# Finer scheduling of the FFN matmuls between GRU steps, with the gated product split off and the block order rearranged

A Trainium2 kernel in raw Bass, reviewed for correctness before it was run.

## The reference

~~~python
import numpy as np
import jax
import jax.numpy as jnp
def _softmax(x, axis=-1):
    return jax.nn.softmax(x, axis=axis)
def _gelu(x):
    return jax.nn.gelu(x, approximate=True)
def _silu(x):
    return jax.nn.silu(x)
def _sigmoid(x):
    return jax.nn.sigmoid(x)
def _layernorm(x, axis=-1, eps=1e-05):
    m = jnp.mean(x, axis=axis, keepdims=True)
    v = jnp.var(x, axis=axis, keepdims=True)
    return (x - m) / jnp.sqrt(v + eps)
def _scatter_add(tgt, idx, src, axis=0):
    return tgt.at[idx].add(src)
def _segment_sum(src, seg, n):
    return jax.ops.segment_sum(src, seg, n)
kernel_name = 'mk_adaln_attn_ffn_d1_seqx_r8_0429c1'
def setup_inputs(seed: int=0):
    np.random.seed(seed)
    _w = jnp.asarray
    def _rec_inputs():
        import jax
        import jax.numpy as jnp
        _rk = jax.random.key(seed)
        x = -0.000125 + 0.9999 * jax.random.normal(jax.random.fold_in(_rk, 1), (8, 128, 256), jnp.float32)
        _lenS = 128 - jax.random.randint(jax.random.fold_in(_rk, 7), (8,), 0, max(1, 128 // 4) + 1, jnp.int32)
        _lenS2 = 128 - jax.random.randint(jax.random.fold_in(_rk, 8), (8,), 0, max(1, 128 // 4) + 1, jnp.int32)
        cond_2048 = 7.82532e-05 + 0.0100527 * jax.random.normal(jax.random.fold_in(_rk, 11), (8, 256), jnp.float32)
        return (x, cond_2048)
    x, cond_2048 = _rec_inputs()
    def _L0_cond_setup():
        import jax, jax.numpy as jnp
        import numpy as np
        NUM_BLOCKS = 8
        NUM_LAYERS = 4
        EPS = 1e-06
        key = jax.random.key(seed)
        ks = jax.random.split(key, 6)
        B, S, H = (4, 512, 256)
        inputs = jax.random.normal(ks[0], (B, S, H), dtype=jnp.float32)
        query_vectors = jax.random.normal(ks[1], (NUM_LAYERS, H), dtype=jnp.float32) * 0.01
        lim = float(np.sqrt(6.0 / (H + H)))
        Wk = jax.random.uniform(ks[2], (H, H), minval=-lim, maxval=lim, dtype=jnp.float32)
        Wo = jax.random.uniform(ks[3], (H, H), minval=-lim, maxval=lim, dtype=jnp.float32)
        rms_weight = jnp.ones((H,), dtype=jnp.float32)
        ln_gamma = jnp.ones((H,), dtype=jnp.float32)
        ln_beta = jnp.zeros((H,), dtype=jnp.float32)
        return {'inputs': inputs, 'layer_idx': 1, 'rms_weight': rms_weight, 'query_vectors': query_vectors, 'Wk': Wk, 'Wo': Wo, 'ln_gamma': ln_gamma, 'ln_beta': ln_beta}
    _L0_cond_all = _L0_cond_setup()
    _L0_cond_in = {k: v for k, v in _L0_cond_all.items() if k in ('rms_weight', 'Wk', 'Wo', 'ln_gamma', 'ln_beta')}
    del _L0_cond_all
    def _L0_attn_setup():
        import jax, jax.numpy as jnp
        import numpy as np
        B, T, D = (2, 256, 256)
        H, HD = (16, 128)
        HHD = HD // 2
        SCALE = 1.0 / np.sqrt(HHD).astype(np.float32)
        key = jax.random.key(seed)
        ks = jax.random.split(key, 6)
        s = 1.0 / np.sqrt(D).astype(np.float32)
        return {'x': jax.random.normal(ks[0], (B, T, D), jnp.float32), 'Wq': jax.random.normal(ks[1], (D, H * HD), jnp.float32) * s, 'Wk': jax.random.normal(ks[2], (D, H * HD), jnp.float32) * s, 'Wv': jax.random.normal(ks[3], (D, H * HD), jnp.float32) * s, 'Wo': jax.random.normal(ks[4], (H * HD, D), jnp.float32) * s, 'lambda_init': jnp.full((H,), -0.2, jnp.float32)}
    _L0_attn_all = _L0_attn_setup()
    _L0_attn_in = {k: v for k, v in _L0_attn_all.items() if k in ('Wq', 'Wk', 'Wv', 'Wo', 'lambda_init')}
    del _L0_attn_all
    def _L0_cond2_setup():
        import jax, jax.numpy as jnp
        import numpy as np
        B, T, D = (16, 128, 256)
        key = jax.random.key(seed)
        k0, k1, k2, k3 = jax.random.split(key, 4)
        scale = 1.0 / np.sqrt(D)
        return {'initial_state': jax.random.normal(k0, (B, D), jnp.float32), 'inputs': jax.random.normal(k1, (B, T, D), jnp.float32), 'W_ih': jax.random.normal(k2, (D, 3 * D), jnp.float32) * scale, 'W_hh': jax.random.normal(k3, (D, 3 * D), jnp.float32) * scale, 'b_ih': jnp.zeros((3 * D,), jnp.float32), 'b_hh': jnp.zeros((3 * D,), jnp.float32)}
    _L0_cond2_all = _L0_cond2_setup()
    _L0_cond2_in = {k: v for k, v in _L0_cond2_all.items() if k in ('W_ih', 'W_hh', 'b_ih', 'b_hh')}
    del _L0_cond2_all
    def _L0_ffn_setup():
        import jax, jax.numpy as jnp
        import numpy as np
        BLOCK_SIZE = 32
        HIDDEN_SIZE = 256
        MLP_DIM = 2048
        NVFP4_LUT = jnp.array([0.0, 0.5, 1.0, 1.5, 2.0, 3.0, 4.0, 6.0, 0.0, -0.5, -1.0, -1.5, -2.0, -3.0, -4.0, -6.0], dtype=jnp.float32)
        def dequant_nvfp4(W_packed, scales, block=BLOCK_SIZE):
            N = W_packed.shape[0]
            low = W_packed & 15
            high = W_packed >> 4 & 15
            idx = jnp.stack([low, high], axis=-1).reshape(N, -1)
            vals = NVFP4_LUT[idx]
            K = vals.shape[1]
            vals = vals.reshape(N, K // block, block) * scales[:, :, None]
            return vals.reshape(N, K)
        key = jax.random.key(seed)
        ks = jax.random.split(key, 7)
        x = jax.random.normal(ks[0], (4, 32, HIDDEN_SIZE), dtype=jnp.float32)
        gate_W_packed = jax.random.randint(ks[1], (MLP_DIM, HIDDEN_SIZE // 2), 0, 32, dtype=jnp.int32)
        gate_scales = jax.random.uniform(ks[2], (MLP_DIM, HIDDEN_SIZE // BLOCK_SIZE), dtype=jnp.float32) * 0.1 + 0.001
        up_W_packed = jax.random.randint(ks[3], (MLP_DIM, HIDDEN_SIZE // 2), 0, 32, dtype=jnp.int32)
        up_scales = jax.random.uniform(ks[4], (MLP_DIM, HIDDEN_SIZE // BLOCK_SIZE), dtype=jnp.float32) * 0.1 + 0.001
        down_W_packed = jax.random.randint(ks[5], (HIDDEN_SIZE, MLP_DIM // 2), 0, 32, dtype=jnp.int32)
        down_scales = jax.random.uniform(ks[6], (HIDDEN_SIZE, MLP_DIM // BLOCK_SIZE), dtype=jnp.float32) * 0.1 + 0.001
        return {'x': x, 'gate_W_packed': gate_W_packed, 'gate_scales': gate_scales, 'up_W_packed': up_W_packed, 'up_scales': up_scales, 'down_W_packed': down_W_packed, 'down_scales': down_scales}
    _L0_ffn_all = _L0_ffn_setup()
    _L0_ffn_in = {k: v for k, v in _L0_ffn_all.items() if k in ('gate_W_packed', 'gate_scales', 'up_W_packed', 'up_scales', 'down_W_packed', 'down_scales')}
    del _L0_ffn_all
    return {'x': x, 'cond_2048': cond_2048, 'L0_cond_rms_weight': _L0_cond_in['rms_weight'], 'L0_cond_Wk': _L0_cond_in['Wk'], 'L0_cond_Wo': _L0_cond_in['Wo'], 'L0_cond_ln_gamma': _L0_cond_in['ln_gamma'], 'L0_cond_ln_beta': _L0_cond_in['ln_beta'], 'L0_attn_Wq': _L0_attn_in['Wq'], 'L0_attn_Wk': _L0_attn_in['Wk'], 'L0_attn_Wv': _L0_attn_in['Wv'], 'L0_attn_Wo': _L0_attn_in['Wo'], 'L0_attn_lambda_init': _L0_attn_in['lambda_init'], 'L0_cond2_W_ih': _L0_cond2_in['W_ih'], 'L0_cond2_W_hh': _L0_cond2_in['W_hh'], 'L0_cond2_b_ih': _L0_cond2_in['b_ih'], 'L0_cond2_b_hh': _L0_cond2_in['b_hh'], 'L0_ffn_gate_W_packed': _L0_ffn_in['gate_W_packed'], 'L0_ffn_gate_scales': _L0_ffn_in['gate_scales'], 'L0_ffn_up_W_packed': _L0_ffn_in['up_W_packed'], 'L0_ffn_up_scales': _L0_ffn_in['up_scales'], 'L0_ffn_down_W_packed': _L0_ffn_in['down_W_packed'], 'L0_ffn_down_scales': _L0_ffn_in['down_scales']}
def reference(x, cond_2048, L0_cond_rms_weight, L0_cond_Wk, L0_cond_Wo, L0_cond_ln_gamma, L0_cond_ln_beta, L0_attn_Wq, L0_attn_Wk, L0_attn_Wv, L0_attn_Wo, L0_attn_lambda_init, L0_cond2_W_ih, L0_cond2_W_hh, L0_cond2_b_ih, L0_cond2_b_hh, L0_ffn_gate_W_packed, L0_ffn_gate_scales, L0_ffn_up_W_packed, L0_ffn_up_scales, L0_ffn_down_W_packed, L0_ffn_down_scales):
    import jax
    import jax.numpy as jnp
    def _L0_cond_ref(inputs, layer_idx, rms_weight, query_vectors, Wk, Wo, ln_gamma, ln_beta):
        import jax, jax.numpy as jnp
        import numpy as np
        NUM_BLOCKS = 8
        NUM_LAYERS = 4
        EPS = 1e-06
        B, S, H = inputs.shape
        block_size = max(1, S // NUM_BLOCKS)
        n_blocks = S // block_size
        block_repr = inputs.reshape(B, n_blocks, block_size, H).sum(axis=2)
        keys = jnp.einsum('bnh,kh->bnk', block_repr, Wk)
        rms = jnp.sqrt(jnp.mean(keys * keys, axis=-1, keepdims=True) + EPS)
        keys = keys / rms * rms_weight
        q = query_vectors[layer_idx]
        scores = jnp.einsum('bnh,h->bn', keys, q)
        attn = jax.nn.softmax(scores, axis=-1)
        attended = jnp.einsum('bn,bnh->bh', attn, block_repr)
        attended = jnp.broadcast_to(attended[:, None, :], (B, S, H))
        proj = jnp.einsum('bsh,kh->bsk', attended, Wo)
        x = inputs + proj
        mu = jnp.mean(x, axis=-1, keepdims=True)
        var = jnp.mean((x - mu) ** 2, axis=-1, keepdims=True)
        out = (x - mu) / jnp.sqrt(var + EPS) * ln_gamma + ln_beta
        return out
    def _L0_attn_ref(x, Wq, Wk, Wv, Wo, lambda_init):
        import jax, jax.numpy as jnp
        import numpy as np
        B, T, D = (2, 256, 256)
        H, HD = (16, 128)
        HHD = HD // 2
        SCALE = 1.0 / np.sqrt(HHD).astype(np.float32)
        b, t, d = x.shape
        q = (x @ Wq).reshape(b, t, H, HD).transpose(0, 2, 1, 3)
        k = (x @ Wk).reshape(b, t, H, HD).transpose(0, 2, 1, 3)
        v = (x @ Wv).reshape(b, t, H, HD).transpose(0, 2, 1, 3)
        q1, q2 = (q[..., :HHD], q[..., HHD:])
        k1, k2 = (k[..., :HHD], k[..., HHD:])
        scores1 = jnp.einsum('bhtc,bhsc->bhts', q1, k1) * SCALE
        scores2 = jnp.einsum('bhtc,bhsc->bhts', q2, k2) * SCALE
        causal = jnp.tril(jnp.ones((t, t), bool))
        neg_inf = jnp.float32(-jnp.inf)
        scores1 = jnp.where(causal[None, None], scores1, neg_inf)
        scores2 = jnp.where(causal[None, None], scores2, neg_inf)
        attn1 = jax.nn.softmax(scores1, axis=-1)
        attn2 = jax.nn.softmax(scores2, axis=-1)
        lam = jax.nn.sigmoid(lambda_init)[None, :, None, None]
        diff_attn = attn1 - lam * attn2
        out = jnp.einsum('bhts,bhsd->bhtd', diff_attn, v)
        out = out.transpose(0, 2, 1, 3).reshape(b, t, H * HD)
        return out @ Wo
    def _L0_cond2_ref(initial_state, inputs, W_ih, W_hh, b_ih, b_hh):
        import jax, jax.numpy as jnp
        import numpy as np
        B, T, D = (16, 128, 256)
        def cell(h, x):
            gi = x @ W_ih + b_ih
            gh = h @ W_hh + b_hh
            i_r, i_z, i_n = jnp.split(gi, 3, axis=-1)
            h_r, h_z, h_n = jnp.split(gh, 3, axis=-1)
            r = jax.nn.sigmoid(i_r + h_r)
            z = jax.nn.sigmoid(i_z + h_z)
            n = jnp.tanh(i_n + r * h_n)
            h_new = (1.0 - z) * n + z * h
            return (h_new, h_new)
        xs = jnp.swapaxes(inputs, 0, 1)
        _, hs = jax.lax.scan(cell, initial_state, xs)
        return jnp.swapaxes(hs, 0, 1)
    def _L0_ffn_ref(x, gate_W_packed, gate_scales, up_W_packed, up_scales, down_W_packed, down_scales):
        import jax, jax.numpy as jnp
        import numpy as np
        BLOCK_SIZE = 32
        HIDDEN_SIZE = 256
        MLP_DIM = 2048
        NVFP4_LUT = jnp.array([0.0, 0.5, 1.0, 1.5, 2.0, 3.0, 4.0, 6.0, 0.0, -0.5, -1.0, -1.5, -2.0, -3.0, -4.0, -6.0], dtype=jnp.float32)
        def dequant_nvfp4(W_packed, scales, block=BLOCK_SIZE):
            N = W_packed.shape[0]
            low = W_packed & 15
            high = W_packed >> 4 & 15
            idx = jnp.stack([low, high], axis=-1).reshape(N, -1)
            vals = NVFP4_LUT[idx]
            K = vals.shape[1]
            vals = vals.reshape(N, K // block, block) * scales[:, :, None]
            return vals.reshape(N, K)
        B, S, H = x.shape
        xt = x.reshape(B * S, H)
        Wg = dequant_nvfp4(gate_W_packed, gate_scales)
        Wu = dequant_nvfp4(up_W_packed, up_scales)
        Wd = dequant_nvfp4(down_W_packed, down_scales)
        gate = jnp.einsum('th,nh->tn', xt, Wg)
        up = jnp.einsum('th,nh->tn', xt, Wu)
        gelu = jnp.tanh(0.7978845608028654 * (gate + 0.044715 * gate ** 3)) * gate * 0.5 + gate * 0.5
        inter = gelu * up
        out = jnp.einsum('tn,hn->th', inter, Wd)
        return out.reshape(B, S, H)
    x = x + _L0_attn_ref(_L0_cond_ref(x, 1, L0_cond_rms_weight, cond_2048, L0_cond_Wk, L0_cond_Wo, L0_cond_ln_gamma, L0_cond_ln_beta), L0_attn_Wq, L0_attn_Wk, L0_attn_Wv, L0_attn_Wo, L0_attn_lambda_init)
    x = x + _L0_ffn_ref(_L0_cond2_ref(cond_2048, x, L0_cond2_W_ih, L0_cond2_W_hh, L0_cond2_b_ih, L0_cond2_b_hh), L0_ffn_gate_W_packed, L0_ffn_gate_scales, L0_ffn_up_W_packed, L0_ffn_up_scales, L0_ffn_down_W_packed, L0_ffn_down_scales)
    return x
_drawn_inputs = setup_inputs
def setup_inputs(seed=0):
    import zlib
    import numpy as np
    out = dict(_drawn_inputs(seed))
    spreads = {'L0_cond_rms_weight': (1.0, 0.2),
     'L0_cond_ln_gamma': (1.0, 0.2),
     'L0_cond_ln_beta': (0.0, 0.1),
     'L0_attn_lambda_init': (-0.20000000298023224, 0.6),
     'L0_cond2_b_ih': (0.0, 0.1),
     'L0_cond2_b_hh': (0.0, 0.1)}
    factors = {}
    for name, (base, spread) in spreads.items():
        noise = np.random.default_rng([zlib.crc32(name.encode()), seed]).standard_normal(out[name].shape)
        drawn = base * np.exp(spread * noise) if base else spread * noise
        out[name] = jnp.asarray(drawn.astype(out[name].dtype))
    for name, factor in factors.items():
        out[name] = (out[name] * factor).astype(out[name].dtype)
    return out
~~~

## The kernel before

This version passed the check below.

Parts that the change does not touch are left out, as marked.

~~~python
from contextlib import ExitStack
import numpy as np
import concourse.bass as bass
from concourse import mybir
F32 = mybir.dt.float32
BF16 = mybir.dt.bfloat16
F32R = mybir.dt.float32r
I32 = mybir.dt.int32
ALU = mybir.AluOpType
ACT = mybir.ActivationFunctionType
AX = mybir.AxisListType.X
P = 128
B, T, D = 8, 128, 256
KT = D // P
NBLK = 8
BLK = T // NBLK
H = 16
HD = 128
HHD = HD // 2
SCALE = 1.0 / float(np.sqrt(HHD))
GB = 4
NG = B // GB
UNITS = NG * H
PAIRS = UNITS // 2
W4 = GB * T
MLP = 2048
MT = MLP // P
QB = 32
PK = 3 * P
NQ = 2 * PK // QB
GATES = 3 * D
STEPS = 16
CHUNKS = T // STEPS
QD = 32
NQD = P // QD
FQ = D // NQD
TOK = STEPS * B
NJ = 4
MJ = MT // NJ
BLOCKS = [("last", MJ - 1), ("gate", 0), ("up", 0), ("turn", 0), ("gate", 1), ("in", 0), ("up", 1), ("down", 0),
          ("in", 1), ("gate", 2), ("up", 2), ("down", 1), ("gate", 3), ("up", 3), ("down", 2)]
PIECES = {("in", 0): 2 * KT, ("in", 1): KT, ("turn", 0): 1}
def plan_slots():
    pieces = [(kind, j, i) for kind, j in BLOCKS for i in range(PIECES.get((kind, j), NJ))]
    slots, ends = [[] for _ in range(STEPS)], {}
    for at, (kind, j, i) in enumerate(pieces):
        slot = at * STEPS // len(pieces)
        slots[slot].append((kind, j, i))
        ends[kind, j] = slot
    return slots, ends
SLOTS, ENDS = plan_slots()
SQUARE_AT = [ENDS["gate", j] + 1 for j in range(MJ)]
TANH_AT = [max(SQUARE_AT[j] + 1, ENDS["up", j] + 1) for j in range(MJ)]
GATES_AT = [ENDS["in", i] + 1 for i in range(2)]
FINISH_AT = ENDS["last", MJ - 1] + 1
ROWS_AT = ENDS["turn", 0]
HALF = STEPS // 2
EPS_RMS = 1e-6
EPS_LN = 1e-6
MASKED = -1e30
GELU_A = 0.044715
GELU_C = 0.7978845608028654
def build(nc, x, cond, rms_weight, Wk_c, Wo_c, ln_gamma, ln_beta, Wq, Wk, Wv, Wo, lambda_init,
          W_ih, W_hh, b_ih, b_hh, gate_W, gate_s, up_W, up_s, down_W, down_s, out):
    ctx = ExitStack()
    with ctx:
        def sb(name, shape, dt=F32):
            return ctx.enter_context(nc.sbuf_tensor(name, shape, dt))
        def sem(name):
            return ctx.enter_context(nc.semaphore(name))
        bank = [ctx.enter_context(nc.psum_tensor(f"bank{i}", [P, 512], F32)) for i in range(8)]
        ident = sb("ident", [P, P])
        ident_h = sb("ident_h", [P, P], BF16)
        mask = sb("mask", [P, GB, T], BF16)
        block_of = sb("block_of", [P, NBLK])
        batch_of = sb("batch_of", [B, B, P])
        ones_row = sb("ones_row", [1, P])
        x_at = nc.sbuf_base
        x_xn = sb("x_xn", [P, 2, B, D])
        x_sb, xn = x_xn[:, 0], x_xn[:, 1]
        wk_c = sb("wk_c", [P, KT, D])
        wo_c = sb("wo_c", [P, KT, D])
        wkT_c = sb("wkT_c", [P, KT, D])
        woT_c = sb("woT_c", [P, KT, D])
        gamma = sb("gamma", [P, KT])
        beta = sb("beta", [P, KT])
        rmsw_b = sb("rmsw_b", [B * NBLK, D])
        query_b = sb("query_b", [B * NBLK, D])
        wquery = sb("wquery", [B * NBLK, D])
        blocksT = sb("blocksT", [P, KT, B * NBLK])
        junk64 = sb("junk64", [B * NBLK, D])
# ... lines 92 to 127 left out
        h_hi, h_lo = (nc.alloc_sbuf_tensor_at(name, [P, NG, KT, W4], F32R, offset=x_at + i * 4 * B * D)
                      for i, name in enumerate(("h_hi", "h_lo")))
        qT = sb("qT", [P, W4])
        kT = sb("kT", [P, W4])
# ... lines 132 to 149 left out
        wscaled = sb("wscaled", [P, NQ, QB])
        wguT = sb("wguT", [P, 2 * KT, MLP])
        wdT = sb("wdT", [P, MT, D])
        wih = sb("wih", [P, KT, GATES])
        whh = sb("whh", [P, KT, GATES])
        gate_bias = sb("gate_bias", [P, GATES])
        bias_h = sb("bias_h", [P, 2 * D])
        x_chunk = sb("x_chunk", [P, KT, TOK])
        gates_next = sb("gates_next", [P, NQD, 3 * FQ])
        gates = x_xn.rearrange("p a b d -> p (a b d)").rearrange("p (t f) -> p t f", t=STEPS)
        bias_hn = sb("bias_hn", [P, FQ])
        h_row = sb("h_row", [P, FQ])
        ring = sb("ring", [P, STEPS, KT, QD])
        hchunk = sb("hchunk", [P, KT, TOK])
        r_g = sb("r_g", [P, FQ])
        z_g = sb("z_g", [P, FQ])
# ... lines 166 to 170 left out
        zn = sb("zn", [P, FQ])
        g_sq, g_arg, g_tanh, g_lin = (
            t.rearrange("p n i -> p (n i)")[:, 0:NJ * TOK] for t in (line2, line3, mag, value))
        inter = [qT[:, 0:NJ * TOK], kT[:, 0:NJ * TOK]]
# ... lines 175 to 219 left out
        QB_, KB_, VB_, SB_, TO_, YB_ = 0, 1, 2, (3, 4), 5, (6, 7)
        RN_, Z_, GATE_, UP_, DOWN_, TR_ = 0, 1, (2, 3), (4, 5), 6, 7
# ... lines 222 to 242 left out
        def _(sp):
# ... lines 244 to 294 left out
            def load_gates(c, half):
                if isinstance(c, int) and c == 0:
                    sp.wait_ge(gates_set, 1)
                elif half == 0:
                    sp.wait_ge(preset_z, c * STEPS - HALF)
                else:
                    sp.wait_ge(preset_z, c * STEPS)
                sp.wait_ge(gates_ev, 2 * c + 2)
                rows = slice(half * HALF * B, (half + 1) * HALF * B)
# ... lines 304 to 307 left out
            load_gates(0, 1)
            def store(c, gru, mlp, more, end):
                if end:
                    store_chunk(c - 2)
# ... lines 312 to 314 left out
            def store_chunk(f):
                sp.wait_ge(tr_ev, f + 1)
                sp.dma_start(out[:, bass.ds(f * STEPS, STEPS), :], out_sb[:, :]).then_inc(stored, 16)
            chunks(sp, store)
            store_chunk(CHUNKS - 1)
            sp.wait_ge(stored, 16 * CHUNKS)
        @block.gpsimd
        def _(pool):
# ... lines 323 to 356 left out
            pool.tensor_copy(gates[:, :, 3 * FQ:4 * FQ],
                             bias_hn[:, :].unsqueeze(1).broadcast_to([P, STEPS, FQ])).then_inc(gates_set, 1)
        NCONST = 5
        NGRU = 3 + 2 * NQD
        @block.tensor
        def _(pe):
# ... lines 363 to 393 left out
            pe.matmul(bank[0][:, 0:B * NBLK], ones_row[:, :], row_p.rearrange("a b n -> a (b n)"),
                      start=True, stop=True).then_inc(bcast_mm, 1)
            pe.wait_ge(att_done, 1)
            pe.wait_ge(wcT_ev_a, 1)
# ... lines 398 to 420 left out
            def project(u, g):
                pe.wait_ge(w_lo_done, u + 1)
                for i, (b, done) in enumerate(((QB_, q_mm), (KB_, k_mm))):
                    for k in range(KT):
                        for n, (w_part, h_part) in enumerate(((w_hi, h_hi), (w_hi, h_lo), (w_lo, h_hi))):
                            last = pe.matmul(bank[b][:, :], w_part[:, i, k, :], h_part[:, g, k, :],
                                             start=(k == 0 and n == 0), stop=(k == KT - 1 and n == 2))
                    last.then_inc(done, 1)
            def project_values(p, u, par, g, half):
                if half == 0:
# ... lines 431 to 451 left out
            def project_out(u, start, stop):
                pe.wait_ge(wo_lo_done, u + 1)
                pe.wait_ge(o_ev, u + 1)
                for f in range(KT):
                    for n, (w_part, o_part) in enumerate(((wo_hi, att_hi), (wo_hi, att_lo), (wo_lo, att_hi))):
                        last = pe.matmul(bank[YB_[f]][:, :], w_part[:, f * P:(f + 1) * P], o_part[:, :],
                                         start=(start and n == 0), stop=(stop and n == 2), skip_group_check=True)
                last.then_inc(wo_mm, 1)
            def step(p, u, par, g):
                at = u - g * H if isinstance(u, int) else -1
                pe.wait_ge(q_ev, u + 1)
                pe.wait_ge(k_ev, u + 1)
                if not (isinstance(u, int) and u == 0):
                    pe.wait_ge(exp_done, 2 * u)
                for i in range(2):
                    pe.matmul(bank[SB_[i]][:, :], ident_h[:, :], mask.rearrange("p b s -> p (b s)"),
                              start=True, stop=False, skip_group_check=True)
                for b in range(GB):
                    for i in range(2):
                        rows = slice(i * HHD, (i + 1) * HHD)
                        last = pe.matmul(bank[SB_[i]][:, b * T:(b + 1) * T], qT[rows, b * T:(b + 1) * T],
                                         kT[rows, b * T:(b + 1) * T], start=False, stop=(b == GB - 1),
                                         skip_group_check=True)
                last.then_inc(s_mm, 1)
                if par == 0 and not (isinstance(p, int) and p == 0):
# ... lines 477 to 479 left out
                more = not (isinstance(u, int) and u == UNITS - 1)
                nxt = p + par, u + 1, 1 - par, g + (at == H - 1)
                if more:
                    project(u + 1, g + (at == H - 1))
                if not (isinstance(u, int) and u == 0):
                    if at == 1 and g > 0:
                        pe.wait_ge(y_ev, g)
                    project_out(u - 1, start=(at == 1), stop=(at == 0))
                if more:
                    project_values(*nxt, 0)
                else:
                    keep_warm(QB_, 20)
                if not (isinstance(p, int) and p == 0):
# ... lines 493 to 502 left out
                for b in range(GB):
                    last = pe.matmul(bank[TO_][:, b * T:(b + 1) * T], v[par][:, b, :], diffT[:, b * T:(b + 1) * T],
                                     start=True, stop=True)
                last.then_inc(o_mm, 1)
            project(0, 0)
            for half in range(2):
                project_values(0, 0, 0, 0, half)
            attention(pe, step)
            project_out(UNITS - 1, start=False, stop=True)
            turn_weights(PAIRS - 1)
            pe.wait_ge(gru_in, 16 * NGRU)
            pe.wait_ge(y_ev, NG)
            pe.wait_ge(deq_ev, 2 * PAIRS)
            def gates_in(c, part, i):
                g, k = i // KT, i % KT
                if i == 0:
                    pe.wait_ge(x_chunk_done, c + 1)
                    if part == 1:
                        pe.wait_ge(gates_ev, 2 * c + 1)
                    elif not (isinstance(c, int) and c <= 2):
                        pe.wait_ge(tr_ev, c - 2)
                n0 = (2 * part + g) * D
                last = pe.matmul(bank[TR_][:, g * D:(g + 1) * D], x_chunk[:, k, :], wih[:, k, n0:n0 + D],
                                 start=(k == 0), stop=(k == KT - 1))
                if i == PIECES["in", part] - 1:
                    last.then_inc(gates_mm, 1)
            def recur(t, s):
                w = whh.rearrange("p k (g f) -> p k g f", g=3)
                for b, at, own, preset, done in ((RN_, FQ, slice(0, 3, 2), preset_rn, rn_mm),
                                                 (Z_, 0, slice(1, 2), preset_z, z_mm)):
                    pe.wait_ge(preset, t + 1)
                    n = len(range(3)[own]) * FQ
                    for k in range(KT):
                        for j in range(NQD):
                            last = pe.matmul(bank[b][j * QD:(j + 1) * QD, at:at + n], ring[:, (s - 1) % STEPS, k, :],
                                             w[:, k, own, j * FQ:(j + 1) * FQ], start=False, stop=(k == KT - 1),
                                             skip_group_check=True, tile_position=(0, j * QD))
                    last.then_inc(done, 1)
            def hidden(f, j, n, up):
                if n == 0 and j == 0 and not up:
                    pe.wait_ge(hchunk_done, f + 1)
                if n == 0 and not up and not (isinstance(f, int) and f == 0 and j < 2):
                    pe.wait_ge(inter_done, f * MJ + max(j - 1, 0))
                dst = bank[(UP_ if up else GATE_)[j % 2]]
                m = NJ * j + n
                for k in range(KT):
                    last = pe.matmul(dst[:, n * TOK:(n + 1) * TOK], wguT[:, (KT if up else 0) + k, m * P:(m + 1) * P],
                                     hchunk[:, k, :], start=(k == 0), stop=(k == KT - 1))
                if n == NJ - 1:
                    last.then_inc(up_mm if up else gate_mm, 1)
            def down(f, j, n):
                if n == 0:
                    pe.wait_ge(inter_done, f * MJ + (j + 1))
                    if j == 0 and not (isinstance(f, int) and f == 0):
                        pe.wait_ge(fin_done, f)
                m = NJ * j + n
                for o in range(KT):
                    last = pe.matmul(bank[DOWN_][:, o * TOK:(o + 1) * TOK], wdT[:, m, o * P:(o + 1) * P],
                                     inter[j % 2][:, n * TOK:(n + 1) * TOK], start=(m == 0 and o == 0),
                                     stop=(m == MT - 1), skip_group_check=True)
                if n == NJ - 1:
                    last.then_inc(down_mm, 1)
            def turn_out(f):
                pe.wait_ge(fin_done, f + 1)
                if not (isinstance(f, int) and f >= CHUNKS - 2):
                    pe.wait_ge(gates_ev, 2 * f + 6)
                else:
                    pe.wait_ge(tr_ev, f)
                for o in range(KT):
                    last = pe.transpose(bank[TR_][:, o * P:(o + 1) * P],
                                        fin[:, o, :, :].rearrange("p b t -> p (b t)"), ident[:, :])
                last.then_inc(tr_mm, 1)
            def chunk(c, gru, mlp, more, end):
                f = c - 1
                for s in range(STEPS):
                    if gru:
                        pe.wait_ge(h_ready, c * STEPS + (s + 1))
                        recur(c * STEPS + s, s)
                        if not mlp:
                            keep_warm(DOWN_, 3)
                    for kind, j, n in SLOTS[s]:
                        if kind == "in" and more:
                            gates_in(c + 1, j, n)
                        elif kind == "in" and mlp and gru:
                            keep_warm(UP_[1 - j], 2)
                        if kind in ("gate", "up") and mlp:
                            hidden(f, j, n, kind == "up")
                        if kind == "down" and mlp:
                            down(f, j, n)
                        if kind == "last" and end:
                            down(f - 1, j, n)
                        if kind == "turn" and end:
                            turn_out(f - 1)
            for part in range(2):
                for i in range(PIECES["in", part]):
                    gates_in(0, part, i)
            keep_warm(DOWN_, 20)
            chunks(pe, chunk)
            for n in range(NJ):
                down(CHUNKS - 1, MJ - 1, n)
            turn_out(CHUNKS - 1)
        @block.scalar
        def _(act):
            act.dma_start(wk_c[:, :, :], Wk_c.rearrange("(k p) n -> p k n", p=P)).then_inc(wc_in, 16)
            act.dma_start(wo_c[:, :, :], Wo_c.rearrange("(k p) n -> p k n", p=P)).then_inc(wc_in, 16)
            act.dma_start(rmsw_b[:, :], rms_weight.rearrange("(a n) -> a n", a=1).broadcast_to([B * NBLK, D])).then_inc(row_in, 16)
            act.dma_start(query_b[:, :], cond[1:2, :].broadcast_to([B * NBLK, D])).then_inc(row_in, 16)
            act.dma_start(lam[:, :], lambda_init.rearrange("(a n) -> a n", a=1).broadcast_to([P, H])).then_inc(row_in, 16)
            with nc.allow_non_contiguous_dma(reason="two short vectors onto partitions"):
                act.dma_start(gamma[:, :], ln_gamma.rearrange("(k p) -> p k", p=P)).then_inc(ab_in, 16)
                act.dma_start(beta[:, :], ln_beta.rearrange("(k p) -> p k", p=P)).then_inc(ab_in, 16)
            act.wait_ge(row_in, 16 * n_rows)
            act.activation(lam_e[:, :], lam[:, :], ACT.Exp, scale=-1.0).then_inc(lam_exp, 1)
            act.wait_ge(wcT_mm, 2)
            act.activation(woT_c[:, :, :], cols(1, KT, D), ACT.Copy).then_inc(wcT_ev_a, 1)
            act.wait_ge(dot_done, 1)
            act.activation(junk64a[:, :], bank[3][0:B * NBLK, 0:D], ACT.Square, accum_out=ssq[:, :]).then_inc(ssq_done, 1)
            act.wait_ge(xT_mm, 1)
            xT_flat = xT.rearrange("p k b t -> p (k b t)")
            for n in range(2):
                act.activation(xT_flat[:, n * 512:(n + 1) * 512], bank[4 + n][:, :], ACT.Copy).then_inc(xT_ev, 1)
            act.wait_ge(ms_done, 1)
            act.activation(rms[:, :], ms[:, :], ACT.Sqrt).then_inc(rms_done, 1)
            for n in range(2, 4):
                act.activation(xT_flat[:, n * 512:(n + 1) * 512], bank[4 + n][:, :], ACT.Copy).then_inc(xT_ev, 1)
            act.wait_ge(rows_done, 1)
            act.activation(row_e[:, :, :], row_s[:, :, :], ACT.Exp).then_inc(rexp_done, 1)
            act.wait_ge(var_done, 1)
            act.activation(std[:, :], var_e[:, :], ACT.Sqrt).then_inc(std_done, 1)
            act.wait_ge(ab_in, 32)
            for g in range(NG):
                act.wait_ge(hT_mm, g + 1)
                for k in range(KT):
                    for dst, done in ((hT[:, k, g * W4:(g + 1) * W4], hT_ev), (h_hi[:, g, k, :], h_hi_done)):
                        act.activation(dst, bank[NG * k + g][:, :], ACT.Identity, bias=beta[:, k:k + 1],
                                       scale=gamma[:, k:k + 1]).then_inc(done, 1)
            def split_weights(p, par):
                act.wait_ge(wqkv_in[par], p * 48 + 48)
# ... lines 641 to 651 left out
            def keep_weights(p, part):
                act.wait_ge(deq_mm, 2 * p + (part + 1))
                dst, src = ((wdT[:, bass.ds(p, 1), :].rearrange("p a d -> p (a d)"), bank[VB_][:, 0:D]),
                            (wguT[:, :, bass.ds(p * P, P)], cols(TO_, 2 * KT, P)))[part]
                act.activation(dst, src, ACT.Copy).then_inc(deq_ev, 1)
            def step(p, u, par, g):
                if not (isinstance(u, int) and u == 0):
# ... lines 659 to 692 left out
            preset(0)
            def chunk(c, gru, mlp, more, end):
                f = c - 1
                if mlp:
                    act.wait_ge(h_ready, c * STEPS + 1)
                    if not (isinstance(f, int) and f == 0):
                        act.wait_ge(up_mm, f * MJ)
                    act.activation(hchunk.rearrange("p k (t b) -> p t k b", b=B), ring[:, :, :, 0:B],
                                   ACT.Copy).then_inc(hchunk_done, 1)
                for s in range(STEPS):
                    if gru:
                        t = c * STEPS + s
                        after = s < STEPS - 1 or more
                        act.wait_ge(rn_mm, t + 1)
                        act.activation(r_g[:, :], bank[RN_][:, FQ:2 * FQ], ACT.Sigmoid).then_inc(r_act, 1)
# ... lines 708 to 711 left out
                        if after:
                            if s == HALF - 1:
                                act.wait_ge(half_in[1], (c + 1) * (16 * NQD))
                            elif s == STEPS - 1:
                                act.wait_ge(half_in[0], (c + 2) * (16 * NQD))
                            act.wait_ge(z_act, t + 1)
                            preset((s + 1) % STEPS)
                    if mlp:
                        for j in range(MJ):
                            if s == TANH_AT[j]:
                                act.wait_ge(arg_done, f * MJ + (j + 1))
                                if not (isinstance(f, int) and f == 0 and j == 0):
                                    act.wait_ge(lin_done, f * MJ + j)
                                act.activation(g_tanh, g_arg, ACT.Tanh, scale=GELU_C * GELU_A).then_inc(tanh_done, 1)
                            if s == SQUARE_AT[j]:
                                act.wait_ge(gate_mm, f * MJ + (j + 1))
                                if not (isinstance(f, int) and f == 0 and j == 0):
                                    act.wait_ge(arg_done, f * MJ + j)
                                act.activation(g_sq, bank[GATE_[j % 2]][:, :], ACT.Square).then_inc(sq_done, 1)
                    if s == ROWS_AT and end:
                        rows_out(c - 2)
# ... lines 733 to 740 left out
        def _(dve):
# ... lines 742 to 754 left out
            then(dve.reciprocal(lam_r[:, :], lam_1[:, :]))
            dve.tensor_scalar(neg_lam[:, :], lam_r[:, :], -1.0, None, ALU.mult).then_inc(lam_done, 1)
            dve.wait_ge(keys_mm, 1)
            dve.scalar_tensor_tensor(out=junk64[:, :], in0=bank[3][0:B * NBLK, 0:D], scalar=1.0, in1=wquery[:, :],
                                     op0=ALU.mult, op1=ALU.mult, accum_out=dot[:, :]).then_inc(dot_done, 1)
            dve.wait_ge(ssq_done, 1)
            dve.tensor_scalar(ms[:, :], ssq[:, :], 1.0 / D, EPS_RMS, ALU.mult, ALU.add).then_inc(ms_done, 1)
            dve.wait_ge(rms_done, 1)
            then(dve.reciprocal(rrms[:, :], rms[:, :]))
            dve.tensor_tensor(score_c[:, :], dot[:, :], rrms[:, :], ALU.mult).then_inc(score_done, 1)
            dve.wait_ge(score_mm, 1)
            row = bank[3][0:1, 256:256 + B * NBLK].rearrange("p (b n) -> p b n", b=B)
# ... lines 767 to 772 left out
            dve.tensor_tensor(row_p[:, :, :], row_e[:, :, :], row_r[:, :].unsqueeze(2).broadcast_to([1, B, NBLK]),
                              ALU.mult).then_inc(probs_done, 1)
            dve.wait_ge(bcast_mm, 1)
            then(dve.tensor_tensor(weighted[:, :, :], blocksT[:, :, :],
# ... lines 777 to 794 left out
            for b in range(B):
                dve.tensor_scalar(xn[:, b, :], xn[:, b, :], meanvar[:, b, 0:1], rstd[:, b:b + 1], ALU.subtract,
                                  ALU.mult).then_inc(xn_done, 1)
            dve.wait_ge(hT_mm, NG)
            for g in range(NG):
# ... lines 800 to 810 left out
            def magnitudes(p):
                dve.wait_ge(bits_done, 4 * p + 4)
                dve.tensor_scalar(line2[:, :, :], code[:, :, :], 1.0, -2.0, ALU.mult, ALU.add).then_inc(lines_done, 1)
                dve.tensor_scalar(line3[:, :, :], code[:, :, :], 2.0, -8.0, ALU.mult, ALU.add).then_inc(lines_done, 1)
                dve.wait_ge(lines_done, 2 * p + 2)
                dve.scalar_tensor_tensor(out=mag[:, :, :], in0=code[:, :, :], scalar=0.5, in1=line2[:, :, :],
                                         op0=ALU.mult, op1=ALU.max).then_inc(mag_done, 1)
                dve.wait_ge(mag_done, 2 * p + 1)
                dve.tensor_tensor(mag[:, :, :], mag[:, :, :], line3[:, :, :], ALU.max).then_inc(mag_done, 1)
            def weights(p):
                dve.wait_ge(mag_done, 2 * p + 2)
                dve.tensor_tensor(value[:, :, :].bitcast(I32), mag[:, :, :].bitcast(I32), sign[:, :, :],
# ... lines 823 to 829 left out
                for a in range(2):
                    own = slice(a * nb, (a + 1) * nb)
                    dve.tensor_tensor(wscaled[:, own, :].rearrange("p (k j) q -> p j k q", k=KT),
                                      blocks[:, own, :].rearrange("p (j k) q -> p j k q", k=KT),
                                      scale[:, own, :].rearrange("p (j k) q -> p j k q", k=KT), ALU.mult)
                dve.tensor_tensor(wscaled[:, 2 * nb:, :], blocks[:, 2 * nb:, :], scale[:, 2 * nb:, :],
                                  ALU.mult).then_inc(wscaled_done, 1)
            def step(p, u, par, g):
                h = u - g * H
# ... lines 839 to 841 left out
                for i in range(2):
                    dve.tensor_reduce(neg_max[:, i, :], cols(SB_[i], GB, T), AX, ALU.max, negate=True).then_inc(max_done, 1)
                dve.wait_ge(exp_done, 2 * u + 1)
                dve.reciprocal(rsums[:, 0, :], sums[:, 0, :]).then_inc(rsum_done, 1)
                dve.wait_ge(rsum_done, 2 * u + 1)
                for b in range(GB):
                    dve.tensor_scalar(probs1[:, b, :], exps[:, 0, b, :], rsums[:, 0, b:b + 1], None, ALU.mult)
                dve.wait_ge(exp_done, 2 * u + 2)
                dve.reciprocal(rsums[:, 1, :], sums[:, 1, :]).then_inc(rsum_done, 1)
                dve.wait_ge(rsum_done, 2 * u + 2)
                dve.tensor_scalar(coef2[:, :], rsums[:, 1, :], neg_lam[:, bass.ds(h, 1)], None, ALU.mult).then_inc(coef_done, 1)
                dve.wait_ge(coef_done, u + 1)
                for b in range(GB):
                    last = dve.scalar_tensor_tensor(out=diff[:, b, :], in0=exps[:, 1, b, :], scalar=coef2[:, b:b + 1],
                                                    in1=probs1[:, b, :], op0=ALU.mult, op1=ALU.add)
                    if b % 2:
                        last.then_inc(diff_done, 1)
                if isinstance(u, int) and u == H:
                    residual(0)
                if par == 0:
                    codes(p)
                    magnitudes(p)
                else:
                    weights(p)
                dve.wait_ge(o_hi, u + 1)
                dve.tensor_tensor(att_lo[:, :], bank[TO_][:, :], att_hi[:, :].bitcast(F32), ALU.subtract).then_inc(o_ev, 1)
# ... lines 868 to 875 left out
            then(dve.tensor_tensor(gate_bias[:, 0:2 * D], gate_bias[:, 0:2 * D], bias_h[:, :], ALU.add))
            dve.transpose(ring[:, STEPS - 1, :, :].rearrange("p k q -> p (k q)"), h_row[:, :]).then_inc(h_ready, 1)
            residual(1)
            def tokens(c):
                if not (isinstance(c, int) and c == 0):
                    dve.wait_ge(gates_mm, 2 * c)
                for half in range(2):
                    last = dve.tensor_copy(
                        x_chunk[:, :, half * HALF * B:(half + 1) * HALF * B].rearrange("p k (b t) -> p k b t", b=B),
                        x2T[:, :, bass.ds(c * STEPS + half * HALF, HALF), :].rearrange("p k t b -> p k b t"))
                last.then_inc(x_chunk_done, 1)
            def gates_out(c, part):
# ... lines 888 to 891 left out
                g0, g1 = ((0, 2), (2, 3))[part]
                dst = gates_next.rearrange("p j (g f) -> p g j f", g=3)
                for g in range(g0, g1):
                    last = dve.tensor_tensor(dst[:, (g + 2) % 3, :, :],
                                             bank[TR_][:, (g - g0) * D:(g - g0 + 1) * D].rearrange("p (j f) -> p j f", j=NQD),
                                             gate_bias[:, g * D:(g + 1) * D].rearrange("p (j f) -> p j f", j=NQD), ALU.add)
                last.then_inc(gates_ev, 1)
            dve.wait_ge(y_ev, NG)
            tokens(0)
            gates_out(0, 0)
            gates_out(0, 1)
            def chunk(c, gru, mlp, more, end):
                f = c - 1
                for s in range(STEPS):
                    if gru:
                        t = c * STEPS + s
                        dve.wait_ge(r_act, t + 1)
                        dve.tensor_tensor(r_hn[:, :], bank[RN_][:, 2 * FQ:3 * FQ], r_g[:, :], ALU.mult).then_inc(rhn_done, 1)
                        dve.wait_ge(rhn_done, t + 1)
                        dve.tensor_tensor(n_pre[:, :], bank[RN_][:, 0:FQ], r_hn[:, :], ALU.add).then_inc(npre_done, 1)
                        dve.wait_ge(z_act, t + 1)
                        dve.tensor_scalar(zc[:, :], z_g[:, :], -1.0, 1.0, ALU.mult, ALU.add).then_inc(zc_done, 1)
                        dve.wait_ge(zc_done, t + 1)
                        dve.tensor_tensor(zh[:, :], z_g[:, :], h_row[:, :], ALU.mult)
                        dve.wait_ge(n_act, t + 1)
                        dve.tensor_tensor(zn[:, :], zc[:, :], n_g[:, :], ALU.mult).then_inc(zn_done, 1)
                        dve.wait_ge(zn_done, t + 1)
                        dve.tensor_tensor(h_row[:, :], zn[:, :], zh[:, :], ALU.add).then_inc(hrow_done, 1)
                        dve.wait_ge(hrow_done, t + 1)
                        if s == 0 and mlp:
                            dve.wait_ge(hchunk_done, f + 1)
                        dve.transpose(ring[:, s, :, :].rearrange("p k q -> p (k q)"), h_row[:, :]).then_inc(h_ready, 1)
                    if s == 0 and more:
                        tokens(c + 1)
                    if mlp:
                        for j in range(MJ):
                            n = f * MJ + (j + 1)
                            if s == TANH_AT[j]:
                                dve.wait_ge(tanh_done, n)
                                dve.scalar_tensor_tensor(out=g_lin, in0=g_tanh, scalar=1.0, in1=bank[GATE_[j % 2]][:, :],
                                                         op0=ALU.add, op1=ALU.mult).then_inc(lin_done, 1)
                                dve.wait_ge(lin_done, n)
                                dve.wait_ge(up_mm, n)
                                if not (isinstance(f, int) and f == 0 and j < 2):
                                    dve.wait_ge(down_mm, f * MJ + max(j - 1, 0))
                                dve.scalar_tensor_tensor(out=inter[j % 2], in0=g_lin, scalar=0.5,
                                                         in1=bank[UP_[j % 2]][:, :], op0=ALU.mult,
                                                         op1=ALU.mult).then_inc(inter_done, 1)
                            if s == SQUARE_AT[j]:
                                dve.wait_ge(sq_done, n)
                                dve.scalar_tensor_tensor(out=g_arg, in0=g_sq, scalar=1.0 / GELU_A,
                                                         in1=bank[GATE_[j % 2]][:, :], op0=ALU.add,
                                                         op1=ALU.mult).then_inc(arg_done, 1)
                    for part in range(2):
                        if s == GATES_AT[part] and more:
                            gates_out(c + 1, part)
                    if s == FINISH_AT and end:
                        finish(c - 2)
            def finish(f):
                dve.wait_ge(down_mm, f * MJ + MJ)
                if not (isinstance(f, int) and f == 0):
                    dve.wait_ge(tr_mm, f)
                for o in range(KT):
                    last = dve.tensor_tensor(fin[:, o, :, :].rearrange("p b t -> p t b"),
                                             bank[DOWN_][:, o * TOK:(o + 1) * TOK].rearrange("p (t b) -> p t b", b=B),
                                             x2T[:, o, bass.ds(f * STEPS, STEPS), :], ALU.add)
                last.then_inc(fin_done, 1)
            chunks(dve, chunk)
            finish(CHUNKS - 1)
_INS = ['x', 'cond_2048', 'L0_cond_rms_weight', 'L0_cond_Wk', 'L0_cond_Wo', 'L0_cond_ln_gamma', 'L0_cond_ln_beta',
        'L0_attn_Wq', 'L0_attn_Wk', 'L0_attn_Wv', 'L0_attn_Wo', 'L0_attn_lambda_init',
        'L0_cond2_W_ih', 'L0_cond2_W_hh', 'L0_cond2_b_ih', 'L0_cond2_b_hh',
        'L0_ffn_gate_W_packed', 'L0_ffn_gate_scales', 'L0_ffn_up_W_packed', 'L0_ffn_up_scales',
        'L0_ffn_down_W_packed', 'L0_ffn_down_scales']
_OUTS = [((8, 128, 256), 'float32')]
def kernel(**inputs):
    import numpy as _np
    import concourse.bacc as _bacc
    from concourse import mybir as _mybir
    from concourse.bass_utils import run_bass_kernel_spmd as _run
    nc = _bacc.Bacc("TRN2", target_bir_lowering=False, num_devices=1)
    arrays, args = {}, []
    for name in _INS:
        a = _np.ascontiguousarray(inputs[name])
        arrays[f"in_{name}_dram"] = a
        args.append(nc.dram_tensor(f"in_{name}_dram", a.shape, _mybir.dt.from_np(a.dtype), kind="ExternalInput").ap())
    for i, (shape, dtype) in enumerate(_OUTS):
        dt = _mybir.dt.from_np(_np.dtype(dtype))
        args.append(nc.dram_tensor(f"out_{i}_dram", shape, dt, kind="ExternalOutput").ap())
    build(nc, *args)
    r = _run(nc, [arrays], core_ids=[0])
    got = tuple(r.results[0][f"out_{i}_dram"] for i in range(len(_OUTS)))
    return got[0]
~~~

## The change

The FFN of the previous chunk is threaded through the sixteen GRU steps of the current one. This version cuts the gate, up and down blocks into single matmuls, weights the pieces by cost so that the slots even out, and starts each chunk with a gate block instead of the leftover down block. On VectorE the product with the up projection becomes its own `intermediate` step, placed by `INTER_AT` away from the gate evacuations, and its last instance moves into the next chunk. Some waits are relaxed to the exact block that frees each buffer, so that the recurrent chain is delayed less.

~~~diff
--- before.py
+++ after.py
@@ -36,23 +36,26 @@
 FQ = D // NQD
 TOK = STEPS * B
 NJ = 4
 MJ = MT // NJ
-BLOCKS = [("last", MJ - 1), ("gate", 0), ("up", 0), ("turn", 0), ("gate", 1), ("in", 0), ("up", 1), ("down", 0),
+BLOCKS = [("gate", 0), ("last", MJ - 1), ("up", 0), ("gate", 1), ("turn", 0), ("up", 1), ("in", 0), ("down", 0),
           ("in", 1), ("gate", 2), ("up", 2), ("down", 1), ("gate", 3), ("up", 3), ("down", 2)]
 PIECES = {("in", 0): 2 * KT, ("in", 1): KT, ("turn", 0): 1}
 def plan_slots():
-    pieces = [(kind, j, i) for kind, j in BLOCKS for i in range(PIECES.get((kind, j), NJ))]
-    slots, ends = [[] for _ in range(STEPS)], {}
-    for at, (kind, j, i) in enumerate(pieces):
-        slot = at * STEPS // len(pieces)
+    pieces = [(kind, j, i) for kind, j in BLOCKS for i in range(PIECES.get((kind, j), NJ * KT))]
+    weights = [1 + (kind in ("in", "turn")) for kind, j, i in pieces]
+    slots, ends, done = [[] for _ in range(STEPS)], {}, 0
+    for (kind, j, i), weight in zip(pieces, weights):
+        slot = done * STEPS // sum(weights)
         slots[slot].append((kind, j, i))
         ends[kind, j] = slot
+        done += weight
     return slots, ends
 SLOTS, ENDS = plan_slots()
 SQUARE_AT = [ENDS["gate", j] + 1 for j in range(MJ)]
-TANH_AT = [max(SQUARE_AT[j] + 1, ENDS["up", j] + 1) for j in range(MJ)]
+TANH_AT = [max(SQUARE_AT[j] + 1, ENDS["up", j]) for j in range(MJ)]
 GATES_AT = [ENDS["in", i] + 1 for i in range(2)]
+INTER_AT = [min({at + 1, at + 2} - {*GATES_AT}) for at in TANH_AT]
 FINISH_AT = ENDS["last", MJ - 1] + 1
 ROWS_AT = ENDS["turn", 0]
 HALF = STEPS // 2
 EPS_RMS = 1e-6
@@ -537,31 +540,31 @@
                             last = pe.matmul(bank[b][j * QD:(j + 1) * QD, at:at + n], ring[:, (s - 1) % STEPS, k, :],
                                              w[:, k, own, j * FQ:(j + 1) * FQ], start=False, stop=(k == KT - 1),
                                              skip_group_check=True, tile_position=(0, j * QD))
                     last.then_inc(done, 1)
-            def hidden(f, j, n, up):
-                if n == 0 and j == 0 and not up:
+            def hidden(f, j, i, up):
+                n, k = i // KT, i % KT
+                if i == 0 and j == 0 and not up:
                     pe.wait_ge(hchunk_done, f + 1)
-                if n == 0 and not up and not (isinstance(f, int) and f == 0 and j < 2):
-                    pe.wait_ge(inter_done, f * MJ + max(j - 1, 0))
+                if i == 0 and not up and not (isinstance(f, int) and f == 0 and j < 2):
+                    pe.wait_ge(inter_done, f * MJ + (j - 1))
                 dst = bank[(UP_ if up else GATE_)[j % 2]]
                 m = NJ * j + n
-                for k in range(KT):
-                    last = pe.matmul(dst[:, n * TOK:(n + 1) * TOK], wguT[:, (KT if up else 0) + k, m * P:(m + 1) * P],
-                                     hchunk[:, k, :], start=(k == 0), stop=(k == KT - 1))
-                if n == NJ - 1:
+                last = pe.matmul(dst[:, n * TOK:(n + 1) * TOK], wguT[:, (KT if up else 0) + k, m * P:(m + 1) * P],
+                                 hchunk[:, k, :], start=(k == 0), stop=(k == KT - 1))
+                if i == NJ * KT - 1:
                     last.then_inc(up_mm if up else gate_mm, 1)
-            def down(f, j, n):
-                if n == 0:
+            def down(f, j, i):
+                n, o = i // KT, i % KT
+                if i == 0:
                     pe.wait_ge(inter_done, f * MJ + (j + 1))
                     if j == 0 and not (isinstance(f, int) and f == 0):
                         pe.wait_ge(fin_done, f)
                 m = NJ * j + n
-                for o in range(KT):
-                    last = pe.matmul(bank[DOWN_][:, o * TOK:(o + 1) * TOK], wdT[:, m, o * P:(o + 1) * P],
-                                     inter[j % 2][:, n * TOK:(n + 1) * TOK], start=(m == 0 and o == 0),
-                                     stop=(m == MT - 1), skip_group_check=True)
-                if n == NJ - 1:
+                last = pe.matmul(bank[DOWN_][:, o * TOK:(o + 1) * TOK], wdT[:, m, o * P:(o + 1) * P],
+                                 inter[j % 2][:, n * TOK:(n + 1) * TOK], start=(m == 0 and o == 0),
+                                 stop=(m == MT - 1), skip_group_check=True)
+                if i == NJ * KT - 1:
                     last.then_inc(down_mm, 1)
             def turn_out(f):
                 pe.wait_ge(fin_done, f + 1)
                 if not (isinstance(f, int) and f >= CHUNKS - 2):
@@ -579,28 +582,28 @@
                         pe.wait_ge(h_ready, c * STEPS + (s + 1))
                         recur(c * STEPS + s, s)
                         if not mlp:
                             keep_warm(DOWN_, 3)
-                    for kind, j, n in SLOTS[s]:
+                    for kind, j, i in SLOTS[s]:
                         if kind == "in" and more:
-                            gates_in(c + 1, j, n)
+                            gates_in(c + 1, j, i)
                         elif kind == "in" and mlp and gru:
                             keep_warm(UP_[1 - j], 2)
                         if kind in ("gate", "up") and mlp:
-                            hidden(f, j, n, kind == "up")
+                            hidden(f, j, i, kind == "up")
                         if kind == "down" and mlp:
-                            down(f, j, n)
+                            down(f, j, i)
                         if kind == "last" and end:
-                            down(f - 1, j, n)
+                            down(f - 1, j, i)
                         if kind == "turn" and end:
                             turn_out(f - 1)
             for part in range(2):
                 for i in range(PIECES["in", part]):
                     gates_in(0, part, i)
             keep_warm(DOWN_, 20)
             chunks(pe, chunk)
-            for n in range(NJ):
-                down(CHUNKS - 1, MJ - 1, n)
+            for i in range(NJ * KT):
+                down(CHUNKS - 1, MJ - 1, i)
             turn_out(CHUNKS - 1)
         @block.scalar
         def _(act):
             act.dma_start(wk_c[:, :, :], Wk_c.rearrange("(k p) n -> p k n", p=P)).then_inc(wc_in, 16)
@@ -926,28 +929,36 @@
                     if mlp:
                         for j in range(MJ):
                             n = f * MJ + (j + 1)
                             if s == TANH_AT[j]:
+                                if not (isinstance(f, int) and f == 0 and j == 0):
+                                    dve.wait_ge(inter_done, n - 1)
                                 dve.wait_ge(tanh_done, n)
-                                dve.scalar_tensor_tensor(out=g_lin, in0=g_tanh, scalar=1.0, in1=bank[GATE_[j % 2]][:, :],
+                                dve.scalar_tensor_tensor(out=g_lin, in0=g_tanh, scalar=1.0,
+                                                         in1=bank[GATE_[j % 2]][:, :],
                                                          op0=ALU.add, op1=ALU.mult).then_inc(lin_done, 1)
-                                dve.wait_ge(lin_done, n)
-                                dve.wait_ge(up_mm, n)
-                                if not (isinstance(f, int) and f == 0 and j < 2):
-                                    dve.wait_ge(down_mm, f * MJ + max(j - 1, 0))
-                                dve.scalar_tensor_tensor(out=inter[j % 2], in0=g_lin, scalar=0.5,
-                                                         in1=bank[UP_[j % 2]][:, :], op0=ALU.mult,
-                                                         op1=ALU.mult).then_inc(inter_done, 1)
+                            if s == INTER_AT[j]:
+                                intermediate(f, j)
                             if s == SQUARE_AT[j]:
                                 dve.wait_ge(sq_done, n)
                                 dve.scalar_tensor_tensor(out=g_arg, in0=g_sq, scalar=1.0 / GELU_A,
                                                          in1=bank[GATE_[j % 2]][:, :], op0=ALU.add,
                                                          op1=ALU.mult).then_inc(arg_done, 1)
+                    if s == INTER_AT[MJ - 1] - STEPS and end:
+                        intermediate(f - 1, MJ - 1)
                     for part in range(2):
                         if s == GATES_AT[part] and more:
                             gates_out(c + 1, part)
                     if s == FINISH_AT and end:
                         finish(c - 2)
+            def intermediate(f, j):
+                n = f * MJ + (j + 1)
+                dve.wait_ge(lin_done, n)
+                dve.wait_ge(up_mm, n)
+                if not (isinstance(f, int) and f == 0 and j < 2):
+                    dve.wait_ge(down_mm, f * MJ + (j - 1))
+                dve.scalar_tensor_tensor(out=inter[j % 2], in0=g_lin, scalar=0.5, in1=bank[UP_[j % 2]][:, :],
+                                         op0=ALU.mult, op1=ALU.mult).then_inc(inter_done, 1)
             def finish(f):
                 dve.wait_ge(down_mm, f * MJ + MJ)
                 if not (isinstance(f, int) and f == 0):
                     dve.wait_ge(tr_mm, f)
@@ -956,8 +967,9 @@
                                              bank[DOWN_][:, o * TOK:(o + 1) * TOK].rearrange("p (t b) -> p t b", b=B),
                                              x2T[:, o, bass.ds(f * STEPS, STEPS), :], ALU.add)
                 last.then_inc(fin_done, 1)
             chunks(dve, chunk)
+            intermediate(CHUNKS - 1, MJ - 1)
             finish(CHUNKS - 1)
 _INS = ['x', 'cond_2048', 'L0_cond_rms_weight', 'L0_cond_Wk', 'L0_cond_Wo', 'L0_cond_ln_gamma', 'L0_cond_ln_beta',
         'L0_attn_Wq', 'L0_attn_Wk', 'L0_attn_Wv', 'L0_attn_Wo', 'L0_attn_lambda_init',
         'L0_cond2_W_ih', 'L0_cond2_W_hh', 'L0_cond2_b_ih', 'L0_cond2_b_hh',
~~~

## The check

The check is the build for the chip, then a run in the instruction-level simulator with its race detector on. The run must end, and the outputs must be finite and agree with the reference within bounds. The ways it can end:

A. it passes
B. a data race: two accesses to the same memory (SBUF, PSUM or DRAM) that nothing orders, a PSUM bank conflict among them
C. a semaphore race: a wait that different increments can meet, or an increment or clear that is not ordered with a wait and can change what the wait sees
D. deadlock or hang: instructions wait on each other for ever, whether the build finds the cycle, the simulator stops, or the run times out
E. NaN or inf turns up in an output or on the way
F. wrong values: finite, but they differ from the reference by more than the check allows
G. a read of memory that was never written or still holds another tile's data, or an access out of bounds
H. the build refuses the kernel: no space, an operand or instruction that the hardware rules do not allow, or a check of the builder such as low-precision accumulation
I. the chip stops the program with an error

## The review, before the run

**Plan with numbers.** The weights sum to 110, so a slot holds 6.875.
- The ends are gate 1, 4, 10, 13; up 3, 5, 11, 14; down 8, 12, 15; last 2; turn 4; in 6, 8.
- Hence `SQUARE_AT` = [2, 5, 11, 14], `TANH_AT` = [3, 6, 12, 15], `GATES_AT` = [7, 9], `INTER_AT` = [4, 8, 13, 16], `FINISH_AT` = 3 and `ROWS_AT` = 4.

**Gated product counts: safe.**
- `INTER_AT[3]` = 16 never matches inside a chunk. `s == INTER_AT[MJ - 1] - STEPS and end` runs `intermediate(c - 2, 3)` at step 0, and the final call covers chunk 7, so there are 32 increments in order.
- `last` in slot 1 waits for `inter_done` 4f, which VectorE reaches in step 0.

**Relaxed waits: exact.**
- `inter[0]` for (f, 0) was last read by down(f-1, 2), count 4f-1, which is `f * MJ + (j - 1)`. The values for j = 1, 2, 3 are 4f, 4f+1, 4f+2.
- `GATE_` and `UP_` reuse by gate/up(f, j) needs `inter_done` 4f+j-1, which is what it waits for.
- The first chunk with `mlp` appears to be peeled, so no wait for -1 is emitted.

**Scratch: safe.**
- `g_lin` is guarded by the new `inter_done, n - 1`.
- `g_tanh` is guarded by `lin_done`, and `g_sq` by `arg_done`.
- `g_arg` is rewritten only after VectorE has waited for `tanh_done`.

**Deadlock: none found.**
- finish at step 3 follows `last` in slot 2.
- turn in slot 4 follows finish, and `rows_out` at step 4 follows turn.
- in0 in slot 6 follows `tr_ev`, and in1 in slot 8 follows `gates_ev` from step 7.
- down0, down1 and down2 (slots 7, 11, 14) follow products at steps 4, 8 and 13.

**PSUM groups: safe.** A k pair can be split by a slot boundary (gate0 pieces 6 and 7, for example). Only `recur` comes between, on banks 0 and 1.

**Filler matmuls: least trust.** When no further gate input exists, the in pieces become `keep_warm(UP_[1 - j], 2)`. That branch needs `mlp and gru` without `more`, which is chunk c = 7, f = 6. The bank choice belonged to the old order.
- Before, the order was gate1, in0, up1. in0 filled `UP_[1]` = bank 5 while it was free, and up1 then overwrote it with `start=(k == 0)`.
- Now the order is gate1, turn, up1, in0. up1 finishes in slot 5 and increments `up_mm`. The four in0 pieces in slot 6 then issue eight filler matmuls into bank 5.
- The reader is `intermediate(6, 1)` at step `INTER_AT[1]` = 8. It waits for `up_mm` 26, already met by up1, and reads `in1=bank[UP_[j % 2]]` after the filler.
- in1 fills `UP_[0]` in slot 8, after down0 waited for the product that read it, so that one is still safe.

The body of `keep_warm` is not shown. Its other uses, on `QB_` after the last projection and on `DOWN_` before the FFN, suggest it writes throwaway results into an idle bank. up1 fills all 512 columns of bank 5, so any overwrite destroys live data.

The detector should stay silent. VectorE at step 8 has waited for `r_act`, which follows `rn_mm` of step 8, and TensorE issues that after the filler. As the Trainium skill's TensorE page states, matmuls complete in program order. The write is ordered before the read; it is simply the wrong write.

The product for MLP rows 512 to 1023 of chunk 6 is therefore built from filler. down(6, 1) adds it into every output feature of `out[:, 96:112, :]`. That is a quarter of the FFN for an eighth of the tokens, too large for a tolerance. If the filler reads the mask, values near 1e30 stay finite in fp32 through one product and a sum.

**Chances.** A 7%, B 5%, C 1%, D 2%, E 3%, F 80%, G 1%, H 1%, I 0%.

Forecast: F.

## The result

The version gave wrong values.

~~~text
output 0 (8, 128, 256): relative error 1.036e+29 (under 2e-2 is asked for); farthest at (0, 108, 124): -1.172988565345273e+31 for -10.169066429138184
~~~

## The repair

A later version passed the same check. Against the failing version:

~~~diff
--- before.py
+++ after.py
@@ -581,19 +581,20 @@
                     if gru:
                         pe.wait_ge(h_ready, c * STEPS + (s + 1))
                         recur(c * STEPS + s, s)
                         if not mlp:
                             keep_warm(DOWN_, 3)
                     for kind, j, i in SLOTS[s]:
                         if kind == "in" and more:
                             gates_in(c + 1, j, i)
                         elif kind == "in" and mlp and gru:
-                            keep_warm(UP_[1 - j], 2)
+                            pe.wait_ge(inter_done, f * MJ + 1)
+                            keep_warm(UP_[0], 2)
                         if kind in ("gate", "up") and mlp:
                             hidden(f, j, i, kind == "up")
                         if kind == "down" and mlp:
                             down(f, j, i)
                         if kind == "last" and end:
                             down(f - 1, j, i)
                         if kind == "turn" and end:
                             turn_out(f - 1)
             for part in range(2):
~~~

## Why

**The fault.** The change moves `("in", 0)` in `BLOCKS` from before `("up", 1)` to after it. It leaves alone the line that depended on the old place: `keep_warm(UP_[1 - j], 2)`. For j = 0 that line fills `UP_[1]`, which is bank 5, the same bank into which `hidden` writes up block 1.

The branch runs where a chunk has `mlp` and `gru` but not `more`. By the flags that is c = 7, f = 6, the last GRU chunk, which has no next chunk's gate inputs to compute.

**Order of events in that chunk.**
- The pieces weigh 110 in all. The eight pieces of up 1 start at 34 to 41, so they end in slot 5. The last one increments `up_mm` to 26.
- The four pieces of in 0 start at 42, 44, 46 and 48, all in slot 6. Each calls `keep_warm` on bank 5.
- `TANH_AT[1]` is 6 and `GATES_AT` is [7, 9], so `INTER_AT[1]` is 8. There `intermediate(6, 1)` waits for `up_mm` 26, which was met in slot 5, and reads `in1=bank[UP_[j % 2]][:, :]`. By then bank 5 holds what the filler left.
- The product goes to `inter[1]`. down(6, 1) multiplies it by `wdT` and adds it into the output of chunk 6, tokens 96 to 111.

The tool's farthest point, (0, 108, 124), lies in that range. Its size, about 1.2e31, fits a filler whose operands include the -1e30 mask. The body of `keep_warm` is left out, so that source is likely and not proved.

In the old order in 0 came before up 1. The filler landed in bank 5 while it was free, and up 1 then overwrote it with `start=(k == 0)`.

**Why the message is about values.** The filler and the read are ordered. VectorE at step 8 has passed `dve.wait_ge(r_act, t + 1)`. That follows `rn_mm` of the same step, which TensorE issues after slot 6. No two accesses race; the wrong write simply comes last.

**The repair.** The cure is `keep_warm(UP_[0], 2)`. Both in blocks now fill bank 4, and bank 5 keeps up 1 until it is read. Bank 4 is free there: up 0 was consumed by the product at step 4, and up 2 does not begin until slot 10 and starts its groups afresh.

`pe.wait_ge(inter_done, f * MJ + 1)` states that freedom. For f = 6 it waits for 25, the increment of `intermediate(6, 0)`. It cannot hang: VectorE reaches step 4 without anything that TensorE issues from slot 6 on. For in 1 the wait adds nothing new, because down(6, 0) has already waited for the same count and j = 1 already chose `UP_[0]`.

The step order already puts that product before slot 6, since TensorE waits for `h_ready` of later steps. A version with the new bank and without the wait is not run. So whether the race detector needs the wait is open.

The repair removes the overwrite and does not merely quiet the check. It has no unrelated lines. The other parts of the change, `INTER_AT`, the single-matmul pieces and the relaxed waits, stand unaltered in the passing version.

**Not settled.** The tool names only the farthest element. That every wrong value lies in tokens 96 to 111 follows from the code, if `keep_warm` writes no more than the bank it is given; the message does not show it.

## On a chip

Yes: the chip would also write wrong numbers, with no error raised, because the filler is ordered after up 1 and before the read of bank 5. This rests on the code's order and on the Trainium skill's TensorE page, by which matmuls complete in program order; what the filler leaves in the bank depends on a body that is left out.

## The review in hindsight

The review named the cause and the letter. The deciding step was to take a line the change does not touch, `keep_warm(UP_[1 - j], 2)`, and ask whether its bank was still idle under the new `BLOCKS`: "Now the order is gate1, turn, up1, in0. up1 finishes in slot 5 and increments `up_mm`."

It then set the fill in slot 6 against the read at `INTER_AT[1]` = 8 and showed that the wait on `up_mm` 26 was already met. Following the order through `r_act` and `rn_mm` separated F from B. Placing the damage in `out[:, 96:112, :]` and allowing for values near 1e30 agrees with the reported point, token 108 at 1.2e31. It said openly that the body of `keep_warm` was not visible and argued from its other uses.

## What to carry to other kernels

When a schedule's order changes, recheck every line that picks a scratch bank by position, untouched filler and warm-up matmuls included: list the last write, the filler and the read with their slots. A wait on the producer's count does not protect a bank that the same engine overwrites after that count. If some other wait orders that write before the read, as `r_act` did here, it is not a race, and the comparison with the reference is what shows it; if nothing orders the two, it is a race as well. Branches that run only in the last trip need their own pass.
